# A change to a kernel

A Trainium2 kernel in raw Bass. Each change is traced through the code before it is run; then its result is given, and at the end why.

## The inputs

The reference program's inputs, by name, type and shape:

~~~text
x: float32 [4, 512, 256]
fside_16xSxS_0: float32 [16, 512, 512]
cond_64: float32 [4, 64]
mask_BxS_bk0: bool [4, 512]
mask_BxS_bf1: bool [4, 512]
L0_cond_g_in: float32 [256]
L0_cond_null_attn_bias: float32 [16]
L0_cond_Wq: float32 [256, 1024]
L0_cond_Wkv: float32 [256, 128]
L0_cond_Wo: float32 [1024, 256]
L0_cond_g_out: float32 [256]
L0_ffn_weight: float32 [256, 256]
L1_cond_g_norm: float32 [256]
L1_cond_Wq: float32 [256, 1024]
L1_cond_Wkv: float32 [256, 128]
L1_cond_q_scale: float32 [64]
L1_cond_k_scale: float32 [64]
L1_cond_null_attn_bias: float32 [16]
L1_cond_w0: float32 [1, 256]
L1_cond_b0: float32 [256]
L1_cond_g0: float32 [256]
L1_cond_w1: float32 [256, 256]
L1_cond_b1: float32 [256]
L1_cond_g1: float32 [256]
L1_cond_w2: float32 [256, 16]
L1_cond_b2: float32 [16]
L1_cond_Wout: float32 [1024, 256]
L1_cond_g_out: float32 [256]
L1_ffn_w_router: float32 [256, 8]
L1_ffn_w1: float32 [8, 256, 1024]
L1_ffn_w2: float32 [8, 1024, 256]
L1_ffn_bias: float32 [1, 1, 256]
L2_cond_wt: float32 [8, 256]
L2_cond_wg: float32 [8, 64]
L2_cond_w_gate: float32 [8, 256, 128]
L2_cond_w_up: float32 [8, 256, 128]
L2_cond_w_down: float32 [8, 128, 256]
L2_cond_sw_gate: float32 [256, 256]
L2_cond_sw_up: float32 [256, 256]
L2_cond_sw_down: float32 [256, 256]
L2_ffn_Wr: float32 [256, 8]
L2_ffn_W1: float32 [8, 256, 1024]
L2_ffn_W2: float32 [8, 1024, 256]
L3_cond_g_norm: float32 [256]
L3_cond_Wq: float32 [256, 1024]
L3_cond_Wkv: float32 [256, 128]
L3_cond_q_scale: float32 [64]
L3_cond_k_scale: float32 [64]
L3_cond_null_attn_bias: float32 [16]
L3_cond_w0: float32 [1, 256]
L3_cond_b0: float32 [256]
L3_cond_g0: float32 [256]
L3_cond_w1: float32 [256, 256]
L3_cond_b1: float32 [256]
L3_cond_g1: float32 [256]
L3_cond_w2: float32 [256, 16]
L3_cond_b2: float32 [16]
L3_cond_Wout: float32 [1024, 256]
L3_cond_g_out: float32 [256]
L3_ffn_gate_w: float32 [8, 256]
L3_ffn_w1: float32 [8, 256, 512]
L3_ffn_w2: float32 [8, 512, 256]
L3_ffn_w3: float32 [8, 256, 512]
~~~

## The kernel

This version passes the check below. Parts that the changes do not touch are left out, as marked.

~~~python
from contextlib import ExitStack, contextmanager
import concourse.bass as bass
from concourse import mybir
F32 = mybir.dt.float32
BF16 = mybir.dt.bfloat16
I32 = mybir.dt.int32
U8 = mybir.dt.uint8
ALU = mybir.AluOpType
ACT = mybir.ActivationFunctionType
AX = mybir.AxisListType
ds = bass.ds
P = 128
B, S, D = 4, 512, 256
T = B * S
NT = T // P
QT = S // P
KD = D // P
H, DH = 16, 64
HP = H // 2
E = 8
EPS = 1e-5
NEG = -1e30
# ... lines 23 to 25 left out
class Memory:
    cleared = []
# ... lines 28 to 37 left out
        Memory.cleared = self.semaphores
    def sb(self, name, shape, dt=F32):
        return self.stack.enter_context(self.nc.sbuf_tensor(f"{self.prefix}_{name}", shape, dt, side=self.side))
    def ps(self, name, shape, dt=F32):
        return self.stack.enter_context(self.nc.psum_tensor(f"{self.prefix}_{name}", shape, dt))
    def sem(self, name):
        self.semaphores.append(self.nc.alloc_semaphore(name=f"{self.prefix}_{name}"))
        return self.semaphores[-1]
# ... lines 46 to 64 left out
def inverse_root(pool, c, value, op, constant, summed, n, ready):
    pool.tensor_scalar(value, value, constant, None, op).then_inc(summed, 1)
    pool.wait_ge(summed, n)
    pool.tensor_tensor(value, value, c.minus_half[0:value.shape[0], 0:1].to_broadcast(list(value.shape)), ALU.pow).then_inc(ready, 1)
def row(ap_1d, partitions=P):
    n = ap_1d.shape[0]
    return ap_1d.rearrange("(a n) -> a n", a=1).to_broadcast([partitions, n])
CLEARS = 8
def clear_parts(nc, c, buffers):
    parts = [[] for _ in range(CLEARS)]
    for rows in buffers:
        tiles = rows.shape[0] // P
        for n in range(CLEARS):
            a, b = tiles * n // CLEARS, tiles * (n + 1) // CLEARS
            parts[n].append((rows[P * a:P * b, :].rearrange("(t p) d -> p t d", p=P),
                             c.zero[:, 0:rows.shape[1]].unsqueeze(1).to_broadcast([P, b - a, rows.shape[1]])))
    return parts
def make_constants(nc, c, x, spare, iw):
    with ExitStack() as stack:
        m = Memory(nc, stack, "const")
        filled = m.sem("filled")
        done = m.sem("done")
        zeroed = m.sem("zeroed")
        token_i = m.sb("token_i", [P, 2, NT], I32)
        numbered = m.sem("numbered")
# ... lines 90 to 96 left out
                    iw.load(sp)
        @block.vector
        def _(dve):
            nc.vector.memset(c.zero[:, 0:D], 0.0).then_inc(zeroed, 1)
            nc.vector.memset(c.zero[:, D:W], float(NOWHERE)).then_inc(zeroed, 1)
        @block.gpsimd
        def _(pool):
# ... lines 104 to 112 stand in the diff
                               pattern=[[1, P]], channel_multiplier=-1).then_inc(done, 1)
            for k in range(2):
                pool.iota(token_i[:, k, :], pattern=[[P, NT]], base=k * T, channel_multiplier=1).then_inc(numbered, 1)
            pool.wait_ge(numbered, 2)
            pool.tensor_copy(c.token[:], token_i[:]).then_inc(done, 1)
            pool.wait_ge(done, 6)
            pool.tensor_copy(c.x_rows[:, :, D], c.token[:, 0, :]).then_inc(done, 1)
            pool.wait_ge(done, 7)
            pool.wait_ge(zeroed, 2)
            for n, semaphore in enumerate(c.first_stores):
                pool.dma_start(spare[P * n:P * (n + 1), :], c.zero[:, 0:D]).then_inc(semaphore, 16)
class RelativeWeights:
    def __init__(self, nc, stack, l, w, side=None):
        m = Memory(nc, stack, f"relw{l}", side=side)
        self.w0, self.b0, self.g0, self.b1, self.g1 = (m.sb(n, [P, D]) for n in ("w0", "b0", "g0", "b1", "g1"))
        self.w1, self.w2, self.b2 = m.sb("w1", [P, KD, D]), m.sb("w2", [P, KD, H]), m.sb("b2", [H, 1])
        self.loaded = m.sem("loaded")
        rows = ((self.w0, w["w0"].rearrange("a n -> (a n)")), (self.b0, w["b0"]), (self.g0, w["g0"]), (self.b1, w["b1"]), (self.g1, w["g1"]))
        self.loads = [(dst[:], row(src), self.loaded) for dst, src in rows]
# ... lines 132 to 134 left out
class RelativeBias:
    def __init__(self, nc, c, l, w, rev, stack, banks):
# ... lines 137 to 139 left out
        self.w1, self.w2, self.b2, self.loaded = w.w1, w.w2, w.b2, w.loaded
        self.dist_i, self.dist = m.sb("dist_i", [P, QT], I32), m.sb("dist", [P, QT])
        self.hid, self.act, self.act_t = m.sb("hid", [P, QT, D]), m.sb("act", [P, QT, D]), m.sb("act_t", [P, KD, S])
# ... lines 143 to 146 left out
        self.o_ps = banks[0:H, 0, :]
        names = "dist_made hidden link mv_ready rooting rstd_ready scaled pre_ready act_ready t_ready t_copied h_ready o_ready row_ready".split()
        (self.dist_made, self.hidden, self.link_s, self.mv_ready, self.rooting, self.rstd_ready, self.scaled, self.pre_ready, self.act_ready,
         self.t_ready, self.t_copied, self.h_ready, self.o_ready, self.row_ready) = (m.sem(x) for x in names)
        self.linked = 0
    def link(self, dve, ins):
        self.linked += 1
        ins.then_inc(self.link_s, 1)
        dve.wait_ge(self.link_s, self.linked)
# ... lines 156 to 158 left out
    def distances(self, pool):
        pool.iota(self.dist_i[:], pattern=[[-P, QT]], base=S - 1, channel_multiplier=-1).then_inc(self.dist_made, 1)
# ... lines 161 to 163 left out
    def first_hidden(self, dve):
        dve.wait_ge(self.dist_made, 1)
        self.link(dve, self.nc.vector.tensor_copy(self.dist[:], self.dist_i[:]))
        self.nc.vector.memset(self.out_row[:, S:REV], NEG).then_inc(self.row_ready, 1)
        dve.wait_ge(self.loaded, 16 * 8)
        for t in range(QT):
            self.nc.vector.scalar_tensor_tensor(out=self.hid[:, t, :], in0=self.w0[:], scalar=self.dist[:, t:t + 1], in1=self.b0[:],
                                                op0=ALU.mult, op1=ALU.add).then_inc(self.hidden, 1)
    def second_hidden(self, dve):
        dve.wait_ge(self.h_ready, 1)
        dve.wait_ge(self.act_ready, 1)
        self.nc.vector.tensor_tensor(self.hid[:], self.h_ps, self.b1[:].unsqueeze(1).to_broadcast([P, QT, D]), ALU.add).then_inc(self.hidden, 1)
# ... lines 176 to 183 left out
    def normalise(self, dve, n):
        dve.wait_ge(self.rstd_ready, n + 1)
        for t in range(QT):
            self.nc.vector.tensor_scalar(self.hid[:, t, :], self.hid[:, t, :], self.mv[:, t, 0:1], self.mv[:, t, 1:2],
                                         ALU.subtract, ALU.mult).then_inc(self.scaled, 1)
    def scale(self, dve, n):
        dve.wait_ge(self.scaled, QT * (n + 1))
        g = (self.g0, self.g1)[n]
        self.nc.vector.tensor_tensor(self.hid[:], self.hid[:], g[:].unsqueeze(1).to_broadcast([P, QT, D]), ALU.mult).then_inc(self.pre_ready, 1)
    def copy_turned(self, dve, n):
        dve.wait_ge(self.t_ready, n + 1)
        for k in range(KD):
            self.nc.vector.tensor_copy(self.act_t[:, k, :], self.t_ps[:, k, :]).then_inc(self.t_copied, 1)
    def last_row(self, dve):
        dve.wait_ge(self.o_ready, 1)
        self.nc.vector.tensor_scalar(self.out_row[:, 0:S], self.o_ps, self.b2[:, 0:1], None, ALU.add).then_inc(self.row_ready, 1)
# ... lines 200 to 212 left out
    def product(self, pe):
        pe.wait_ge(self.t_copied, KD)
# ... lines 215 to 218 left out
    def last_product(self, pe):
        pe.wait_ge(self.t_copied, 2 * KD)
        for k in range(KD):
            last = self.nc.tensor.matmul(self.o_ps, self.w2[:, k, :], self.act_t[:, k, :], start=(k == 0), stop=(k == KD - 1))
        last.then_inc(self.o_ready, 1)
NULLS = 2 * DH + H
class InputWeights:
    def __init__(self, nc, l, w, cond, mask, stack):
        m = Memory(nc, stack, f"inw{l}")
        self.w, self.cond, self.mask, self.cosine = w, cond, mask, l != 0
        self.g = m.sb("g", [P, KD])
        self.wkv = m.sb("wkv", [P, KD, NULLS])
        self.wq = m.sb("wq", [P, KD, H * DH])
        self.mask_w = m.sb("mask_w", [P, T // 4], mybir.dt.uint32)
# ... lines 233 to 239 stand in the diff
        sp.dma_start(self.wq[:], w["Wq"].rearrange("(k p) n -> p k n", p=P)).then_inc(loaded, 16)
        sp.dma_start(self.wkv[:, :, 0:2 * DH], w["Wkv"].rearrange("(k p) n -> p k n", p=P)).then_inc(loaded, 16)
        sp.dma_start(self.null_k[:], row(self.cond[0:1, :].rearrange("a d -> (a d)"))).then_inc(loaded, 16)
# ... lines 243 to 250 stand in the diff
        m = Memory(nc, stack, f"outw{l}", side="right")
        self.w_out, self.g_out, self.cond, self.ternary = w_out, g_out, cond, ternary
        self.wo, self.g, self.null_v = m.sb("wo", [P, HP, D]), m.sb("g", [P, D]), m.sb("null_v", [P, 1])
        self.loaded, self.ternary_loaded = m.sem("loaded"), m.sem("ternary_loaded")
        if ternary is not None:
            self.ternary_w = m.sb("ternary_w", [P, KD, D])
    def load(self, sp):
# ... lines 258 to 260 left out
        sp.dma_start(self.g[:], row(self.g_out)).then_inc(self.loaded, 16)
        for n in range(2):
            sp.dma_start(self.null_v[DH * n:DH * (n + 1), :], self.cond[1:2, :].rearrange("a d -> d a")).then_inc(self.loaded, 16)
def attention_inputs(nc, c, l, iw, stack, block, relative=None, combine=None):
    cosine = l != 0
    m = Memory(nc, stack, f"in{l}")
    g, wkv, wq, null_bias, null_k, qs, ks, loaded = iw.g, iw.wkv, iw.wq, iw.null_bias, iw.null_k, iw.qs, iw.ks, iw.loaded
    mask_u = iw.mask_w[:].bitcast(U8)
    nsq, nn = m.sb("nsq", [P, DH]), m.sb("nn", [P, 1])
    stats, mv = m.sb("stats", [P, B, QT, 6]), m.sb("mv", [P, B, QT, 2])
    xn = c.h
    kf, ksq, kn = m.sb("kf", [P, B, QT, DH]), m.sb("ksq", [P, QT, DH]), m.sb("kn", [P, B, QT])
    kdup = [m.sb(f"kdup{n}", [P, QT, 2, DH]) for n in range(2)]
    sq = [m.sb(f"sq{n}", [P, H, DH]) for n in range(2)]
    q_sb = [m.sb(f"q_sb{n}", [P, H, DH]) for n in range(4)] if cosine else None
    qn = m.sb("qn", [P, NT, H])
    x_ps = m.ps("x_ps", [P, KD, S])
    q_ps = [m.ps(f"q_ps{n}", [P, 2, S]) for n in range(2)]
# ... lines 279 to 286 stand in the diff
    (q_ready, q_copied, q_squared, q_kept, qt_ready, qt_copied_a, qt_copied_v, nsn_scaled, nsn_ready) = (m.sem(s) for s in names)
    wide_q = [(b, i) for b in range(B) for i in range(HP)]
    @block.sync
    def _(sp):
        if com is not None:
            com.sync(sp)
        for to, weight, semaphore in rel_loads:
            sp.dma_start(to, weight).then_inc(semaphore, 16)
        if rel is not None:
            rel.store(sp)
    def nulls_of(b, n):
        return c.nsn[:, b, n, :]
    @block.gpsimd
    def _(pool):
# ... lines 301 to 307 stand in the diff
            pool.wait_ge(mv_ready, QT * (b + 1))
            inverse_root(pool, c, mv[:, b, :, 1], ALU.add, EPS, rooting, b + 1, rstd_ready)
        if cosine and com is None:
            null_norm()
        pool.wait_ge(loaded, iw.all_loaded)
        for b in range(B):
            if cosine:
                for j in range(QT):
# ... lines 316 to 322 left out
                    pool.wait_ge(kv_read, 3 * (b + 1))
                    pool.tensor_tensor(nulls_of(b, j), nulls_of(b, j), qn[:, t, :], ALU.mult).then_inc(nsn_scaled, 1)
                    pool.wait_ge(nsn_scaled, t + 1)
                    pool.tensor_tensor(nulls_of(b, j), nulls_of(b, j), null_bias[:], ALU.subtract).then_inc(nsn_ready, 1)
            else:
                if rel is not None and b == 0:
                    rel.distances(pool)
                pool.wait_ge(kv_read, 3 * (b + 1))
                for j in range(QT):
                    pool.tensor_tensor(nulls_of(b, j), nulls_of(b, j), null_bias[:], ALU.subtract).then_inc(nsn_ready, 1)
# ... lines 333 to 336 left out
    def _(dve):
        linked = [0]
        def link(ins):
            linked[0] += 1
            ins.then_inc(link_s, 1)
            dve.wait_ge(link_s, linked[0])
        def null_and_mask():
            dve.wait_ge(loaded, iw.all_loaded)
            if cosine:
                nc.vector.tensor_tensor(nsq[:], null_k[:], null_k[:], ALU.mult).then_inc(link_s, 1)
                nc.vector.scalar_tensor_tensor(out=ks[:], in0=qs[:], scalar=8.0, in1=ks[:], op0=ALU.mult, op1=ALU.mult).then_inc(link_s, 1)
# ... lines 348 to 358 stand in the diff
            flat = wq[:].rearrange("p k (h d) -> p (k h) d", d=DH)
            pair = null_k[:].unsqueeze(1).to_broadcast([P, H, DH])
            for k in range(KD):
                link(nc.vector.scalar_tensor_tensor(out=sq[k][:], in0=flat[:, H * k:H * (k + 1), :], scalar=-1.0 if cosine else -DH ** -0.5, in1=pair,
                                                    op0=ALU.mult, op1=ALU.mult))
                nc.vector.tensor_reduce(wkv[:, k, 2 * DH:], sq[k][:], AX.X, ALU.add).then_inc(wn_ready, 1)
        def statistics(b):
# ... lines 366 to 369 left out
            for t in range(QT):
                nc.vector.bn_stats(stats[:, b, t, :], c.x[:, QT * b + t, :]).then_inc(link_s, 1)
            linked[0] += QT
            dve.wait_ge(link_s, linked[0])
            for t in range(QT):
                nc.vector.bn_aggr(mv[:, b, t, :], stats[:, b, t, :]).then_inc(mv_ready, 1)
        def normalise(b):
            dve.wait_ge(rstd_ready, b + 1)
            for t in range(QT):
                nc.vector.tensor_scalar(xn[:, QT * b + t, :], c.x[:, QT * b + t, :], mv[:, b, t, 0:1], mv[:, b, t, 1:2],
                                        ALU.subtract, ALU.mult).then_inc(xn_ready, 1)
        def square_keys(b):
            dve.wait_ge(kv_read, 3 * (b + 1))
            link(nc.vector.tensor_tensor(ksq[:], kf[:, b, :, :], kf[:, b, :, :], ALU.mult))
            nc.vector.tensor_reduce(kn[:, b, :], ksq[:], AX.X, ALU.add).then_inc(k_summed, 1)
            dve.wait_ge(k_summed, b + 1)
        def keys(b):
            dve.wait_ge(kv_read, 3 * (b + 1))
# ... lines 388 to 390 left out
            if b >= 2:
                dve.wait_ge(kt_ready, b - 1)
            for n in range(2):
                if cosine:
                    nc.vector.tensor_tensor(kdup[b % 2][:, :, n, :], kf[:, b, :, :], ks[:].unsqueeze(1).to_broadcast([P, QT, DH]), ALU.mult).then_inc(kdup_ready, 1)
                else:
                    nc.vector.tensor_scalar(kdup[b % 2][:, :, n, :], kf[:, b, :, :], DH ** -0.5, None, ALU.mult).then_inc(kdup_ready, 1)
        def sum_q(t):
            dve.wait_ge(q_squared, t + 1)
            nc.vector.tensor_reduce(qn[:, t, :], sq[t % 2][:], AX.X, ALU.add).then_inc(q_summed, 1)
        def keep_q(t):
            dve.wait_ge(q_copied, t + 1)
            dve.wait_ge(q_root, t + 1)
            nc.vector.tensor_tensor(q_sb[t % 4][:], q_sb[t % 4][:], qn[:, t, :].unsqueeze(2).to_broadcast([P, H, DH]), ALU.mult).then_inc(q_kept, 1)
        def take_qt(n):
            b, i = wide_q[n]
            dve.wait_ge(q_ready, n + 1)
            nc.vector.tensor_copy(c.qt[:, i, S * b:S * (b + 1)], q_ps[n // 2 % 2][:, n % 2, :]).then_inc(qt_copied_v, 1)
# ... lines 409 to 632 left out
def attention(nc, c, l, bias_of, causal_select, ow, clears):
    cosine = l != 0
    ORDER = (0, 3, 1, 2)
    TOGETHER = (4, 2, 1, 1)
    NG = HP * QT
    ROUND = QT * B
    units = [(B * (QT * i + j) + b, i, q, b, TOGETHER[q]) for i in range(HP) for j, q in enumerate(ORDER) for b in range(0, B, TOGETHER[q])]
    NU = len(units)
    last_of = [max(u for u in range(NU) if units[u][0] // B == G) for G in range(NG)]
    group_after = {u: G for G, u in enumerate(last_of)}
    turns = []
    for u in range(NU + 3):
        if u < NU:
# ... lines 646 to 651 stand in the diff
        if cosine:
            bias = [[m.sb(f"bias{n}{hh}", [P, S]) for hh in range(2)] for n in range(2)]
        else:
# ... lines 655 to 671 stand in the diff
        def bias_ap(i, q, hh):
            return bias[i % 2][hh][:, P * (QT - 1 - q):S] if cosine else bias[i % 2][hh][q][:]
        def turn_of(u):
            return turn_number["unit", u]
        def turn_of_sums(G):
            return turn_number["sums", G]
        def item(u, hh, k):
            first, _, _, _, n = units[u]
            return 2 * first + n * hh + k + 1
        def items(u, hh):
            return item(u, hh, units[u][4] - 1)
        def turned_tile(e, blocks):
            return t_ps[e % 2][:, :, 0:blocks, :].rearrange("p n c s -> p c n s")
        def pt_and_turned(u):
            _, _, q, _, n = units[u]
            blocks = 2 * n * (q + 1)
            return pt[u % 4][:, 0:P * blocks].rearrange("p (c n s) -> p c n s", n=2, s=DH), turned_tile(turn_of(u), blocks)
# ... lines 689 to 693 left out
        def taken_by_vector(u):
            _, _, q, b, n = units[u]
            return q == 0 or b // n % 2 == 1
        @block.sync
        def _(sp):
            if cosine:
                sp.wait_ge(c.band_stored[l], 16)
            for i in range(HP):
                if i >= 2:
                    sp.wait_ge(s_read, 2 * ROUND * (i - 1))
                if i == 2:
                    ow.load(sp)
                if cosine:
                    for hh in range(2):
                        sp.dma_start(bias[i % 2][hh][:], bias_of(i, hh)).then_inc(bias_loaded[i % 2][0], 16)
                else:
                    for q in ORDER:
                        for hh in range(2):
                            sp.dma_start(bias[i % 2][hh][q][:], bias_of(i, hh, q)).then_inc(bias_loaded[i % 2][q], 16)
                for dst, src in clears[i] if clears else ():
                    sp.dma_start(dst, src).then_inc(c.rows_cleared[l], 16)
        @block.gpsimd
        def _(pool):
            def select(i, q):
                if causal_select:
                    pool.wait_ge(bias_loaded[i % 2][q], 32 * (i // 2 + 1))
                    for hh in range(2):
# ... lines 721 to 733 stand in the diff
                pool.wait_ge(rinv_ready, G + 1)
                if G:
                    pool.wait_ge(turned, 2 * (turn_of_sums(G - 1) + 1))
                pool.tensor_copy(rexp[:], group_ap(rinv, G).unsqueeze(3).to_broadcast([P, B, 2, DH])).then_inc(rexp_ready, 1)
                pool.tensor_tensor(group_ap(c.p_null, G), group_ap(c.p_null, G), group_ap(rinv, G), ALU.mult).then_inc(null_out, 1)
            pool.wait_ge(null_out, NG)
        @block.vector
        def _(dve):
            def largest(u):
                first, i, q, b, n = units[u]
                keys = P * (q + 1)
                if b == 0:
                    if causal_select:
                        dve.wait_ge(bias_ready, 2 * (first // B + 1))
                    elif first % ROUND == 0:
                        dve.wait_ge(bias_loaded[i % 2][0], 32 * (i // 2 + 1))
                for hh in range(2):
                    h = 2 * i + hh
# ... lines 752 to 760 stand in the diff
                e = turn_of(u)
                dve.wait_ge(turned, 2 * (e + 1))
                if u >= 4:
                    dve.wait_ge(pv_done, u - 3)
                nc.vector.tensor_copy(*pt_and_turned(u)).then_inc(t_copied[e % 2], 1)
            def invert(G):
                dve.wait_ge(sum_ready, G + 1)
                nc.vector.reciprocal(group_ap(rinv, G), group_ap(rsum, G)).then_inc(rinv_ready, 1)
            def put_out(G):
                i, q = group(G)
                e = turn_of_sums(G)
# ... lines 772 to 778 stand in the diff
                    largest(u + 1)
                if u - 5 in group_after:
                    put_out(group_after[u - 5])
                if 2 <= u < NU + 2 and taken_by_vector(u - 2):
                    take_pt(u - 2)
                if u - 2 in group_after:
                    invert(group_after[u - 2])
            dve.wait_ge(out_ready, NG)
        @block.scalar
        def _(a):
            def exponentials(u):
                first, i, q, b, n = units[u]
                keys = P * (q + 1)
                for hh in range(2):
                    h = 2 * i + hh
                    for k in range(n):
                        a.wait_ge(s_read, item(u, hh, k))
                        if u >= 4 and hh == 0 and k == 0:
                            a.wait_ge(turned, 2 * (turn_of(u - 4) + 1))
                        at = slice(keys * k, keys * (k + 1))
                        nc.scalar.activation(pr[u % 4][:, hh, at], sc[u % 4][:, hh, at], ACT.Exp, scale=-1.0, bias=nmax[:, b + k, q, h:h + 1],
                                             accum_out=rsum[:, b + k, q, h:h + 1]).then_inc(p_ready, 1)
            def null_keys(G):
                a.wait_ge(null_less, G + 1)
                nc.scalar.activation(group_ap(c.p_null, G), group_ap(c.p_null, G), ACT.Exp).then_inc(null_ready, 1)
            def take_pt(u):
                e = turn_of(u)
                a.wait_ge(turned, 2 * (e + 1))
                if u >= 4:
                    a.wait_ge(pv_done, u - 3)
                nc.scalar.activation(*pt_and_turned(u), ACT.Copy).then_inc(t_copied[e % 2], 1)
# ... lines 810 to 818 stand in the diff
                if u in group_after:
                    null_keys(group_after[u])
                if 2 <= u < NU + 2 and not taken_by_vector(u - 2):
                    take_pt(u - 2)
                if u - 4 in group_after:
                    take_rb(group_after[u - 4])
        @block.tensor
        def _(pe):
            def scores(u):
                first, i, q, b, n = units[u]
                keys = P * (q + 1)
                for hh in range(2):
                    d = slice(DH * hh, DH * (hh + 1))
# ... lines 832 to 845 stand in the diff
                _, _, q, _, n = units[u]
                e = turn_of(u)
                if e >= 2:
                    pe.wait_ge(t_copied[e % 2], e // 2)
                for hh in range(2):
                    for k in range(n):
                        pe.wait_ge(p_ready, item(u, hh, k))
                        for kb in range(q + 1):
                            for half in range(2):
                                d = slice(DH * half, DH * (half + 1))
                                at = P * ((q + 1) * k + kb)
                                last = nc.tensor.transpose(t_ps[e % 2][:, half, (q + 1) * (n * hh + k) + kb, :], pr[u % 4][d, hh, at:at + P], c.ident[d, d])
                                if hh == 1 and k == n - 1 and kb == q:
                                    last.then_inc(turned, 1)
            def turn_sums(G):
                e = turn_of_sums(G)
                pe.wait_ge(t_copied[e % 2], e // 2)
                pe.wait_ge(rexp_ready, G + 1)
                for b in range(B):
                    for n in range(2):
                        d = slice(DH * n, DH * (n + 1))
                        last = nc.tensor.transpose(t_ps[e % 2][:, n, b, :], rexp[d, b, :, :].rearrange("p n d -> p (n d)"), c.ident[d, d])
                        if b == B - 1:
                            last.then_inc(turned, 1)
            def values(u):
                first, _, q, b, n = units[u]
                e = turn_of(u)
                pe.wait_ge(t_copied[e % 2], e // 2 + 1)
                if b == 0 and u:
                    pe.wait_ge(out_ready, first // B)
# ... lines 876 to 881 left out
                last.then_inc(pv_done, 1)
# ... lines 883 to 893 left out
def attention_output(nc, c, l, ow, later, stack, block, next_part, inputs):
    m = Memory(nc, stack, f"out{l}", side="right")
    wo, g, null_v, loaded = ow.wo, ow.g, ow.null_v, ow.loaded
# ... lines 897 to 903 left out
    cleared, cols_ready, nw_ready, nw_copied = (m.sem(x) for x in ("cleared", "cols_ready", "nw_ready", "nw_copied"))
    pn_ready, pn_copied, y_ready, centred, h_ready, link_s = (m.sem(x) for x in ("pn_ready", "pn_copied", "y_ready", "centred", "h_ready", "link"))
# ... lines 906 to 956 left out
    def _(dve):
        linked = [0]
        def link(ins):
            linked[0] += 1
            ins.then_inc(link_s, 1)
            dve.wait_ge(link_s, linked[0])
# ... lines 963 to 980 left out
        for n in range(2):
            rows = slice(DH * n, DH * (n + 1))
# ... lines 983 to 1040 left out
class TernaryLinear:
# ... lines 1042 to 1044 left out
        self.w, self.loaded, self.w_t = ow.ternary_w, ow.ternary_loaded, m.sb("w_t", [P, KD, D])
# ... lines 1046 to 1049 left out
        self.s_ps = self.y_ps[:, 0, 0:1]
# ... lines 1051 to 1078 left out
    def vector_second(self, dve):
        nc, w, part, scale = self.nc, self.w, self.part, self.scale
        ROUND = 12582912.0
        linked = [0]
        def link(ins):
            linked[0] += 1
            ins.then_inc(self.link_s, 1)
            dve.wait_ge(self.link_s, linked[0])
# ... lines 1087 to 1092 left out
    def add_half(self, dve, b, n):
        at = slice(QT * b + 2 * n, QT * b + 2 * n + 2)
        dve.wait_ge(self.y_ready, 2 * b + n + 1)
        self.nc.vector.scalar_tensor_tensor(out=self.c.x[:, at, :], in0=self.y_ps[:], scalar=self.scale[:, 0:1], in1=self.c.x[:, at, :],
                                            op0=ALU.mult, op1=ALU.add).then_inc(self.x_ready, 1)
# ... lines 1098 to 1103 left out
    def tensor_first(self, pe):
        pe.wait_ge(self.part_ready, 1)
        self.nc.tensor.matmul(self.s_ps, self.c.ones_f[:], self.part[:], start=True, stop=True).then_inc(self.sum_ready, 1)
# ... lines 1107 to 1133 left out
    def tensor_after(self, pe, b):
        self.half(pe, b, 1)
    def tensor_last(self, pe):
        pass
class Shared:
    pass
def shared(nc, stack):
# ... lines 1141 to 1147 stand in the diff
    c.xt = c.xt_flat[:, 0:KD * T].rearrange("p (k t) -> p k t", k=KD)
    c.copy_rows = c.xt_flat[:, 0:2 * QT * W].rearrange("p (t d) -> p t d", d=W)
    c.two_xt = c.xt_flat[:, 2 * QT * W:].rearrange("p (n k s) -> p n k s", n=2, k=KD)
    c.token = m.sb("token", [P, 2, NT])
    c.zero = m.sb("zero", [P, W])
    c.x_loaded, c.rows_cleared = [m.sem(f"x_loaded{b}") for b in range(B)], {l: m.sem(f"rows_cleared{l}") for l in (0, 1)}
    c.band_stored = {l: m.sem(f"band_stored{l}") for l in (1, 3)}
    c.rev_stored = {l: m.sem(f"rev_stored{l}") for l in (1, 3)}
    return c
def output_memory(nc, stack, c, l):
    m = Memory(nc, stack, f"mem{l}", side="right")
    c.p_null = m.sb("p_null", [P, B, QT, H])
    c.qt = m.sb("qt", [P, HP, T])
    c.out_t = c.qt
def attention_memory(nc, stack, c, l):
    m = Memory(nc, stack, f"mem{l}k", side="right")
    c.kt = m.sb("kt", [P, B, S])
    c.v = m.sb("v", [P, NT, DH])
    c.kmask = m.sb("kmask", [P, B, S], BF16)
    c.nsn = m.sb("nsn", [P, B, QT, H])
def band_bias(band):
    def bias_of(i, hh):
        return band[i * 2 + hh, :, :]
# ... lines 1171 to 1177 left out
        self.rows = E * self.span
class RouterWeights:
    def __init__(self, nc, stack, mx, w_router, cond=None, w_cond=None, side=None):
# ... lines 1181 to 1183 left out
        self.loaded, self.conditioned = m.sem("loaded"), cond is not None
# ... lines 1185 to 1190 left out
        self.all_loaded = 16 * len(self.loads)
class Router:
# ... lines 1193 to 1196 left out
        self.src_rows, self.src, self.xt_of, self.copy_rows, self.number, self.cleared = src_rows, src_rows[:, :, 0:D], xt_of, copy_rows, number, cleared
        self.ahead, self.wr, self.wr_rows, self.loaded = ahead, rw.wr, rw.wr_rows, rw.loaded
# ... lines 1199 to 1205 left out
        self.chosen, self.earlier = m.sb("chosen", [P, E]), m.sb("earlier", [P, B, E])
        self.sel, self.sel_b = m.sb("sel", [P, NT + 1, E], BF16), m.sb("sel_b", [P, B, E], BF16)
        self.desc_i, self.desc = m.sb("desc_i", [P, E], I32), m.sb("desc", [P, E])
        self.base_i, self.base = m.sb("base_i", [P, E], I32), m.sb("base", [P, E])
# ... lines 1210 to 1226 left out
    def link(self, dve, ins):
        self.linked += 1
        ins.then_inc(self.link_s, 1)
        dve.wait_ge(self.link_s, self.linked)
# ... lines 1231 to 1254 left out
    def pool(self, pool, b):
        pool.wait_ge(self.pos_ready, b + 1)
        for k in range(self.mx.top):
            if k:
                pool.wait_ge(self.doubled, 2 * (b + 1))
            for t in range(QT * b, QT * (b + 1)):
                rows = self.copy_rows[:, QT * (b % self.copies) + t % QT, :] if k else self.src_rows[:, t, :]
# ... lines 1262 to 1344 left out
    def vector_ahead(self, dve, b):
        V, mx, lg, tmp, red, largest = self.nc.vector, self.mx, self.lg, self.tmp, self.red, self.largest
        at = slice(QT * b, QT * (b + 1))
# ... lines 1348 to 1379 left out
    def vector(self, dve, b):
        V, mx = self.nc.vector, self.mx
        at = slice(QT * b, QT * (b + 1))
        rank = self.r_ps[:, 0:QT, :]
        base = self.base[:].unsqueeze(1).to_broadcast([P, QT, E])
# ... lines 1385 to 1442 left out
def experts_by_capacity(nc, c, mx, cw, sorted_rows, expert_rows, r, func, bias=None, later=(), ahead=(), inputs=None):
# ... lines 1444 to 1446 left out
    with ExitStack() as stack:
# ... lines 1448 to 1459 left out
        (xt_ready, xt_copied, h_ready, hid_ready, y_ready, y_copied, bias_loaded, prepared, idx_copied) = (m.sem(x) for x in names)
# ... lines 1461 to 1463 left out
        R = E // 2
        YT = max(CT // 2, 1)
        x_rows = sorted_rows[0:mx.rows, :].rearrange("(e t p) d -> e p t d", e=E, p=P)
        @block.sync
        def _(sp):
# ... lines 1469 to 1481 left out
            with sp.Fori(0, R - 1) as i:
                for n in range(2):
                    done = sp.to_reg(i * (2 * YT) + YT * (n + 1) + 1)
# ... lines 1485 to 1494 left out
        def _(pool):
# ... lines 1496 to 1499 left out
            with pool.Fori(0, R) as i:
                for n in range(2):
                    for y in range(YT):
                        done = pool.to_reg(i * (2 * YT) + YT * n + y + 1 + 1)
# ... lines 1504 to 1595 left out
        self.loaded, self.wd_loaded = m.sem("loaded"), m.sem("wd_loaded")
# ... lines 1597 to 1602 left out
def experts_by_tile(nc, c, mx, tw, sorted_rows, expert_rows, r, ahead=()):
    F = mx.hidden
    FC = F // P
    G = 4
    wa, wb, wd = tw.wa, tw.wb, tw.wd
    with ExitStack() as stack:
# ... lines 1609 to 1623 left out
        R = mx.tiles // G
        stored, stored_0 = zip(*(m.pool_dma_sem(f"stored{n}", R) for n in range(G)))
        names = "xt_ready xt_copied ab_ready act_ready lin_ready hid_ready ht_ready ht_copied y_ready y_copied idx_copied".split()
        (xt_ready, xt_copied, ab_ready, act_ready, lin_ready, hid_ready, ht_ready, ht_copied, y_ready, y_copied, idx_copied) = (m.sem(x) for x in names)
# ... lines 1628 to 1630 left out
        def _(sp):
            def load(t, n):
                at = sp.value_load(r.tile[0:1, ds(t, 1)], min_val=0, max_val=E * T // P - 1)
# ... lines 1634 to 1638 left out
            with sp.Fori(0, R - 1) as i:
                for n in range(G):
                    turned = sp.to_reg(i * G + n + 1)
# ... lines 1642 to 1647 left out
        def _(pool):
            with pool.Fori(0, R) as i:
                for n in range(G):
                    done = pool.to_reg(i * G + n + 1)
# ... lines 1652 to 1757 left out
class Combine:
# ... lines 1759 to 1762 left out
        self.rows = [m.sb(f"rows{b}", [P, mx.top, QT, D]) for b in range(B)]
        self.loaded = [m.sem(f"loaded{b}") for b in range(B)]
# ... lines 1765 to 1769 left out
    def vector(self, dve, b):
        top = self.mx.top
        dve.wait_ge(self.loaded[b], 16 * top)
        for k in range(top):
            if k:
                dve.wait_ge(self.half_added, QT * (b + 1))
            for t in range(QT):
                at = QT * b + t
# ... lines 1778 to 1783 left out
        self.wgu, self.wd, self.loaded = m.sb("wgu", [P, KD, 2, D]), m.sb("wd", [P, KD, D]), m.sem("loaded")
# ... lines 1785 to 1791 left out
        self.wgu, self.wd, self.loaded = weights.wgu, weights.wd, weights.loaded
# ... lines 1793 to 2012 left out
def build(nc, d, out):
# ... lines 2014 to 2023 left out
    Memory.cleared, Memory.pool_dma_semaphores = [], {}
    with ExitStack() as stack:
# ... lines 2026 to 2029 left out
        done = {n: scratch(f"expert_{n}", [mx.top * T, D]) for n, mx in mixtures.items()}
# ... lines 2031 to 2037 left out
        def input_weights(l, stack):
            g, mask = ("g_in", "mask_BxS_bk0") if l == 0 else ("g_norm", "mask_BxS_bf1")
# ... lines 2040 to 2054 left out
        def cleared(l):
# ... lines 2056 to 2059 left out
                both = m.ps("both", [P, 2 * QT + 1, E])
# ... lines 2061 to 2164 left out
~~~

## The check

Each version is built for the chip and then run in the instruction-level simulator with its race detector on. The run must end, and the outputs must be finite and agree with the reference within bounds. A version can fail by a data race, a semaphore race, a deadlock, NaN or inf, wrong values, a read of memory that it has not written, or a refusal by the build. The simulator fills memory that was never written with NaN and refuses most reads of bytes that still belong to an earlier tile.

## Change 1, to the kernel above

~~~diff
--- before.py
+++ after.py
@@ -104,9 +104,14 @@
             pool.memset(c.ident[:], 0.0).then_inc(filled, 1)
             pool.memset(c.before[:], 1.0).then_inc(filled, 1)
             pool.memset(c.ones_b[:], 1.0).then_inc(done, 1)
+            pool.memset(c.lead[:], 0.0).then_inc(filled, 1)
             pool.memset(c.ones_f[:], 1.0).then_inc(done, 1)
             pool.memset(c.minus_half[:], -0.5).then_inc(done, 1)
-            pool.wait_ge(filled, 2)
+            pool.wait_ge(filled, 3)
+            for n in range(2):
+                pool.affine_select(out=c.lead[:], in_=c.lead[:], compare_op=ALU.not_equal, fill=1.0, base=-DH * n,
+                                   pattern=[[0, P]], channel_multiplier=1).then_inc(filled, 1)
+                pool.wait_ge(filled, 4 + n)
             pool.affine_select(out=c.ident[:], in_=c.ident[:], compare_op=ALU.not_equal, fill=1.0, base=0,
                                pattern=[[-1, P]], channel_multiplier=1).then_inc(done, 1)
             pool.affine_select(out=c.before[:], in_=c.before[:], compare_op=ALU.is_gt, fill=0.0, base=0,
@@ -233,7 +238,7 @@
         self.null_bias, self.null_k = m.sb("null_bias", [P, H]), m.sb("null_k", [P, DH])
         self.qs, self.ks = m.sb("qs", [P, DH]), m.sb("ks", [P, DH])
         self.loaded = m.sem("loaded")
-        self.all_loaded = 16 * (7 + (2 if self.cosine else 0))
+        self.all_loaded = 16 * (6 + (2 if self.cosine else 0))
     def load(self, sp):
         w, loaded = self.w, self.loaded
         sp.dma_start(self.g[:], w["g"].rearrange("(k p) -> p k", p=P)).then_inc(loaded, 16)
@@ -243,8 +248,7 @@
         if self.cosine:
             sp.dma_start(self.qs[:], row(w["q_scale"])).then_inc(loaded, 16)
             sp.dma_start(self.ks[:], row(w["k_scale"])).then_inc(loaded, 16)
-        for n in range(2):
-            sp.dma_start(self.mask_w[DH * n:DH * n + 1, :], self.mask.rearrange("b s -> (b s)").rearrange("(a n) -> a n", a=1)).then_inc(loaded, 16)
+        sp.dma_start(self.mask_w[:], row(self.mask.rearrange("b s -> (b s)"))).then_inc(loaded, 16)
         sp.dma_start(self.null_bias[:], row(w["null_attn_bias"])).then_inc(loaded, 16)
 class OutputWeights:
     def __init__(self, nc, l, w_out, g_out, cond, stack, ternary=None):
@@ -279,8 +283,8 @@
     qt_ps = m.ps("qt_ps", [P, HP, P])
     rel, rel_loads = relative(stack, qt_ps[:].rearrange("p h s -> p (h s)").rearrange("p (k s) -> p k s", k=KD)) if relative is not None else (None, [])
     com = combine(stack) if combine is not None else None
-    names = "cleared link xn_ready xt_ready xt_copied kv_ready kv_read kdup_ready kt_ready kt_copied wn_ready".split()
-    (cleared, link_s, xn_ready, xt_ready, xt_copied, kv_ready, kv_read, kdup_ready, kt_ready, kt_copied, wn_ready) = (m.sem(s) for s in names)
+    names = "link xn_ready xt_ready xt_copied kv_ready kv_read kdup_ready kt_ready kt_copied wn_ready".split()
+    (link_s, xn_ready, xt_ready, xt_copied, kv_ready, kv_read, kdup_ready, kt_ready, kt_copied, wn_ready) = (m.sem(s) for s in names)
     names = "mv_ready rooting rstd_ready null_summed null_floored null_root k_summed k_floored k_root q_summed q_floored q_root".split()
     (mv_ready, rooting, rstd_ready, null_summed, null_floored, null_root, k_summed, k_floored, k_root, q_summed, q_floored, q_root) = (m.sem(s) for s in names)
     names = "q_ready q_copied q_squared q_kept qt_ready qt_copied_a qt_copied_v nsn_scaled nsn_ready".split()
@@ -301,7 +305,6 @@
         def null_norm():
             pool.wait_ge(null_summed, 1)
             inverse_root(pool, c, nn[:], ALU.max, 1e-24, null_floored, 1, null_root)
-        pool.memset(c.kmask[:], 0.0).then_inc(cleared, 1)
         if com is not None:
             null_norm()
         for b in range(B):
@@ -348,11 +351,7 @@
                 linked[0] += 2
                 dve.wait_ge(link_s, linked[0])
                 nc.vector.tensor_reduce(nn[:], nsq[:], AX.X, ALU.add).then_inc(null_summed, 1)
-            dve.wait_ge(cleared, 1)
-            for n in range(2):
-                at = slice(DH * n, DH * n + 1)
-                link(nc.vector.tensor_scalar(c.kmask[at, :, :], mask_u[at, :].rearrange("a (b s) -> a b s", b=B), 1.0, -NEG,
-                                             ALU.subtract, ALU.mult))
+            link(nc.vector.tensor_scalar(c.kmask[:], mask_u.rearrange("p (b s) -> p b s", b=B), 1.0, -NEG, ALU.subtract, ALU.mult))
             if cosine:
                 dve.wait_ge(null_root, 1)
                 link(nc.vector.scalar_tensor_tensor(out=null_k[:], in0=null_k[:], scalar=nn[:, 0:1], in1=ks[:], op0=ALU.mult, op1=ALU.mult))
@@ -646,6 +645,14 @@
             turns.append(("unit", u))
         if u - 2 in group_after:
             turns.append(("sums", group_after[u - 2]))
+    POOL_MASKED = (0, 1, 2) if cosine else ()
+    BM = 4
+    RB = 1 if cosine else 2
+    PER_ROUND = NU // HP
+    POOL_MASKED_AT = ((), (5, 6, 7, 8), (), (PER_ROUND,))
+    MASKED_WITHIN = ((), (), (9, 10), ())
+    masked_units = [u for u in range(NU) if units[u][2] in POOL_MASKED]
+    masked_number = {u: n for n, u in enumerate(masked_units)}
     turn_number = {turn: e for e, turn in enumerate(turns)}
     with ExitStack() as stack:
         m = Memory(nc, stack, f"att{l}")
@@ -655,17 +662,18 @@
             bias = [[[m.sb(f"bias{n}{hh}{q}", [P, P * (q + 1)]) for q in range(QT)] for hh in range(2)] for n in range(2)]
         sc = [c.h_flat[:, 2 * S * n:2 * S * (n + 1)].rearrange("p (h s) -> p h s", h=2) for n in range(4)]
         pr = [m.sb(f"pr{n}", [P, 2, S]) for n in range(4)]
+        bm = [m.sb(f"bm{n}", [P, 2, S]) for n in range(BM if POOL_MASKED else 0)]
         pt = [m.sb(f"pt{n}", [P, 2 * S]) for n in range(4)]
         nmax, rsum, rinv = (m.sb(x, [P, B, QT, H]) for x in ("nmax", "rsum", "rinv"))
         rexp = m.sb("rexp", [P, B, 2, DH])
-        rb_sb = [m.sb(f"rb_sb{n}", [P, B, P]) for n in range(2)]
+        rb_sb = [m.sb(f"rb_sb{n}", [P, B, P]) for n in range(RB)]
         s_ps = [m.ps(f"s_ps{n}", [P, S]) for n in range(3)]
         t_ps = [m.ps(f"t_ps{n}", [P, 2, 2 * QT, DH]) for n in range(2)]
         o_ps = m.ps("o_ps", [P, B, P])
         bias_loaded = [[m.sem(f"bias_loaded{n}{q}") for q in range(1 if cosine else QT)] for n in range(2)]
-        names = ("bias_ready s_ready s_read p_ready turned pv_done null_less null_ready sum_ready rinv_ready rexp_ready "
+        names = ("bias_ready masked s_ready s_read p_ready turned pv_done null_less null_ready sum_ready rinv_ready rexp_ready "
                  "out_ready null_out").split()
-        (bias_ready, s_ready, s_read, p_ready, turned, pv_done, null_less, null_ready, sum_ready, rinv_ready, rexp_ready,
+        (bias_ready, masked, s_ready, s_read, p_ready, turned, pv_done, null_less, null_ready, sum_ready, rinv_ready, rexp_ready,
          out_ready, null_out) = (m.sem(x) for x in names)
         t_copied = [m.sem(f"t_copied{n}") for n in range(2)]
         block = stack.enter_context(nc.Block())
@@ -721,13 +729,36 @@
                         diag = bias[i % 2][hh][q][:, P * q:P * (q + 1)]
                         pool.affine_select(out=diag, in_=diag, compare_op=ALU.is_ge, fill=NEG, base=0,
                                            pattern=[[-1, P]], channel_multiplier=1).then_inc(bias_ready, 1)
+            def mask_bias(u):
+                first, i, q, b, n = units[u]
+                keys = P * (q + 1)
+                if causal_select:
+                    pool.wait_ge(bias_ready, 2 * (first // B + 1))
+                elif first % ROUND == 0:
+                    pool.wait_ge(bias_loaded[i % 2][0], 32 * (i // 2 + 1))
+                if masked_number[u] >= BM:
+                    pool.wait_ge(s_read, items(masked_units[masked_number[u] - BM], 1))
+                for hh in range(2):
+                    out = bm[masked_number[u] % BM][:, hh, 0:keys * n].rearrange("p (b n) -> p b n", b=n)
+                    pool.tensor_tensor(out, bias_ap(i, q, hh).unsqueeze(1).to_broadcast([P, n, keys]), c.kmask[:, b:b + n, 0:keys],
+                                       ALU.add).then_inc(masked, 1)
+            def mask_ahead(G, which):
+                for u in which[G % QT]:
+                    if PER_ROUND * (G // QT) + u < NU:
+                        mask_bias(PER_ROUND * (G // QT) + u)
             for q in ORDER[0:2]:
                 select(0, q)
+            if POOL_MASKED:
+                mask_bias(0)
             for G in range(NG):
                 if G + 2 < NG:
                     select(*group(G + 2))
+                if POOL_MASKED:
+                    mask_ahead(G, POOL_MASKED_AT)
                 pool.wait_ge(s_read, 2 * B * (G + 1))
                 pool.tensor_tensor(group_ap(c.p_null, G), group_ap(nmax, G), group_ap(c.nsn, G), ALU.subtract).then_inc(null_less, 1)
+                if POOL_MASKED:
+                    mask_ahead(G, MASKED_WITHIN)
                 pool.wait_ge(null_ready, G + 1)
                 pool.wait_ge(p_ready, 2 * B * (G + 1))
                 pool.tensor_tensor(group_ap(rsum, G), group_ap(rsum, G), group_ap(c.p_null, G), ALU.add).then_inc(sum_ready, 1)
@@ -752,9 +783,12 @@
                     dve.wait_ge(s_ready, 2 * u + hh + 1)
                     if u >= 4:
                         dve.wait_ge(p_ready, items(u - 4, hh))
+                    if u in masked_number:
+                        dve.wait_ge(masked, 2 * masked_number[u] + hh + 1)
                     for k in range(n):
                         at = slice(keys * k, keys * (k + 1))
-                        nc.vector.tensor_tensor_reduce(sc[u % 4][:, hh, at], s_ps[(2 * u + hh) % 3][:, at], bias_ap(i, q, hh), -1.0,
+                        add = bm[masked_number[u] % BM][:, hh, at] if u in masked_number else bias_ap(i, q, hh)
+                        nc.vector.tensor_tensor_reduce(sc[u % 4][:, hh, at], s_ps[(2 * u + hh) % 3][:, at], add, -1.0,
                                                        c.nsn[:, b + k, q, h:h + 1], ALU.add, ALU.min,
                                                        nmax[:, b + k, q, h:h + 1]).then_inc(s_read, 1)
             def take_pt(u):
@@ -772,7 +806,7 @@
                 dve.wait_ge(t_copied[e % 2], e // 2 + 1)
                 dve.wait_ge(pv_done, last_of[G] + 1)
                 nc.vector.tensor_tensor(c.out_t[:, i, :].rearrange("p (b q s) -> p b q s", b=B, q=QT)[:, :, q, :],
-                                        o_ps[:], rb_sb[G % 2][:], ALU.mult).then_inc(out_ready, 1)
+                                        o_ps[:], rb_sb[G % RB][:], ALU.mult).then_inc(out_ready, 1)
             largest(0)
             for u in range(NU + 5):
                 if u + 1 < NU:
@@ -810,9 +844,9 @@
             def take_rb(G):
                 e = turn_of_sums(G)
                 a.wait_ge(turned, 2 * (e + 1))
-                if G >= 2:
-                    a.wait_ge(out_ready, G - 1)
-                nc.scalar.activation(rb_sb[G % 2][:].rearrange("p c (n s) -> p c n s", n=2), turned_tile(e, B), ACT.Copy).then_inc(t_copied[e % 2], 1)
+                if G >= RB:
+                    a.wait_ge(out_ready, G - RB + 1)
+                nc.scalar.activation(rb_sb[G % RB][:].rearrange("p c (n s) -> p c n s", n=2), turned_tile(e, B), ACT.Copy).then_inc(t_copied[e % 2], 1)
             for u in range(NU + 4):
                 if u < NU:
                     exponentials(u)
@@ -832,14 +866,15 @@
                     bank = 2 * u + hh
                     if bank >= 3:
                         pe.wait_ge(s_read, items((bank - 3) // 2, (bank - 3) % 2))
-                    nc.tensor.matmul(s_ps[bank % 3][:, 0:keys * n].rearrange("p (b n) -> p b n", b=n), c.ones_b[d, :], c.kmask[d, b:b + n, 0:keys],
-                                     start=True, stop=False)
+                    if u not in masked_number:
+                        nc.tensor.matmul(s_ps[bank % 3][:, 0:keys * n].rearrange("p (b n) -> p b n", b=n), c.lead[d, :], c.kmask[d, b:b + n, 0:keys],
+                                         start=True, stop=False)
                 for k in range(n):
                     tok = slice(S * (b + k) + P * q, S * (b + k) + P * (q + 1))
                     for hh in range(2):
                         d = slice(DH * hh, DH * (hh + 1))
                         last = nc.tensor.matmul(s_ps[(2 * u + hh) % 3][:, keys * k:keys * (k + 1)], c.qt[d, i, tok], c.kt[d, b + k, 0:keys],
-                                                start=False, stop=(k == n - 1))
+                                                start=u in masked_number, stop=u in masked_number or k == n - 1)
                         if k == n - 1:
                             last.then_inc(s_ready, 1)
             def turn(u):
@@ -1141,7 +1176,7 @@
     c = Shared()
     m = Memory(nc, stack, "all")
     c.ident, c.ones_f, c.minus_half = m.sb("ident", [P, P]), m.sb("ones_f", [P, P]), m.sb("minus_half", [P, 1])
-    c.before, c.ones_b = m.sb("before", [P, P], BF16), m.sb("ones_b", [P, P], BF16)
+    c.before, c.ones_b, c.lead = m.sb("before", [P, P], BF16), m.sb("ones_b", [P, P], BF16), m.sb("lead", [P, P], BF16)
     c.x_rows, c.h_flat, c.xt_flat = m.sb("x", [P, NT, W]), m.sb("h", [P, NT * W]), m.sb("xt", [P, 2 * QT * W + 2 * KD * S])
     c.h_rows = c.h_flat[:].rearrange("p (t d) -> p t d", d=W)
     c.x, c.h = c.x_rows[:, :, 0:D], c.h_rows[:, :, 0:D]
~~~

### Trace

**Step 1. The hunks in order.**
- Constants: memset of `c.lead`, two selects into it, `filled` waited to 3, 4, 5.
- `InputWeights`: one 128-row mask DMA replaces two one-row DMAs; `all_loaded` uses 6 instead of 7.
- `attention_inputs`: semaphore `cleared` and the Pool memset of `c.kmask` go; one DVE instruction fills all 128 partitions of `c.kmask`.
- `attention` tables: `POOL_MASKED`, `BM`, `RB`, `masked_number`.
- Memory: 4 `bm` tiles if cosine, `rb_sb` cut to 1 if cosine, semaphore `masked`.
- Pool: `mask_bias`, `mask_ahead`. DVE: wait on `masked`, operand `add`, `rb_sb[G % RB]`. ScalarE: `take_rb` waits by `RB`.
- PE: mask matmul uses `c.lead`, skipped for masked units, whose score matmuls start their own groups.
- `shared`: `c.lead`, bf16 [128,128].

**Step 2. Is `c.lead` right and ordered?** The `filled` increments are ident, before, lead: 3. The wait for 3 precedes the selects. Select n=0 takes the count to 4, waited; n=1 takes it to 5, waited. The Pool rule about cores without a wait is respected. The predicate value is p − 64n, filled with 1.0 where zero, so rows 0 and 64 are ones. `done` before `wait_ge(done, 6)` still gets ones_b, ones_f, minus_half, ident, before, token: 6. Pool has waited for both selects in its own stream; the printed part ends well before attention.

**Step 3. Load count.** DMAs on `loaded`: g, wq, wkv, null_k, mask, null_bias = 6, plus qs and ks if cosine. The constant agrees. The destination is [128,512] uint32, the source 2048 mask bytes broadcast, and a source may repeat.

**Step 4. Who writes `c.kmask`?** DVE waits for `loaded`, then writes [128,4,512] from `mask_u`, 2048 bytes per partition. Value 1 gives 0, value 0 gives −1e30. All partitions are written, so the memset and its wait leave together. `link` adds one increment and waits for its own running total, so later link waits stay aligned. With rows all alike, the product `lead[d,:]` by `kmask[d]` keeps one row, 0 or 64, and yields the mask once. With `ones_b` it would have been 64 times; the change to `lead` covers this, and non-cosine layers use it for every unit.

**Step 5. Unit numbering.** Per i: u0 is q0 with n=4; u1–4 are q3; u5–6 are q1 with n=2; u7–10 are q2. So NU=88 and PER_ROUND=11. Masked units are 0,5,6,7,8,9,10, seven per round. Pool produces 0 at the start, 5–8 at G%4=1, 9–10 within G%4=2, and 11 at G%4=3. That is ascending, matching `masked_number`. At G=31 the index is 77+11=88, refused by `< NU`. DVE waits 2·number+hh+1; total 112 increments.

**Step 6. Is `bm` reused safely?** `items(u,1)` = 2·first+2n, the s_read count after that whole unit. u8 (number 4) waits for u0: 8. u9 (number 5) waits for u5: first=8, n=2, hence 20. For the middle trip i=3, u=41 is number 25 and waits for number 21, unit 33, the round's q0 unit. Both halves have been read each time. Widths: 4·128, 2·256, 384, at most 512. Layout is b-major with stride keys, as DVE's `at` slices it. The operands are all SBUF, legal on GpSimd.

**Step 7. Can Pool read a bias tile that SP overwrites?** The reload for i=2 waits s_read ≥ 32, all reads of round 0. Each masked read of DVE waited on `masked`, which follows Pool's read. That orders Pool before the DMA. Pool itself waits `bias_loaded` at u=0, 11, 22, with later units of the round following on its own queue.

**Step 8. Deadlock between Pool and DVE?** DVE needs u5 at iteration 4. Pool reaches G=1 after `rinv_ready` for G0, given at iteration 2, which needs only `largest(3)`. `invert(G1)` is at iteration 6, after `largest(7)`, whose mask was made at G=1. `invert(G2)` is at iteration 8, after `largest(9)`; u9 and u10 were made before Pool waits for that inverse. u11 is needed at iteration 10; Pool reaches G=3 after iteration 8, and its slot wait is for u7. The cycle stays open in round 0, and round i has the same shape: numbers 7i+1 to 7i+4 wait at latest for unit 11i.

**Step 9. Does RB=1 close a loop?** `take_rb(G)` now waits out_ready ≥ G. The tightest case is G=4 (u11): ScalarE iteration 15, while `put_out(3)` is at DVE iteration 15, after `largest(16)`. `largest(16)` needs p_ready of u12, exponentials already issued, and mask of u16, made at G=5 after `invert(4)` at iteration 13. It also needs scores(16). PE's turn of u15 is two turns after sums(4) and needs `take_rb(4)`. A loop would need turn(15) before scores(16) with scores no more than level with turns; the PE main loop is left out. Yet values(11) already waits for `put_out(3)`, hence scores(16) precedes values(11) in the passing order. Turn(15) before scores(16) would mean scores barely leads; the exact order is unseen. For u5/u6 and u7–10 groups there is an iteration of slack. Overwrite is closed by `a.wait_ge(out_ready, G - RB + 1)`.

**Step 10. PSUM flags.** Masked units issue n matmuls with start=True into disjoint columns of one bank. The Trainium skill's PSUM page says first_mm clears bits, not data; nothing accumulates afterwards, so earlier columns survive. Both banks are waited through `s_read` before either loop writes, since that wait sits outside the new `if`. q3 units keep start=True on the mask and start=False after.

**Step 11. Values.** Score + (bias + mask) replaces (mask + score) + bias. Sums reach about −2e30, finite in fp32; unmasked positions add zero.

**Step 12. Space, cosine.** W is unprinted; take 257. x, h, xt: 16448+16448+16416=49312. Constants, token and zero: about 2952. p_null, qt: 66560. kt, v, kmask, nsn: 17408. Attention: bias 8192, pr 16384, bm 16384, pt 16384, three statistics 3072, rexp 2048, rb 2048 = 64512. Output weights: 8192+1024+4, with ternary 2048 more. The totals are 209964, or 212012 with ternary. The SBUF page leaves about 208 KiB. It fits by about 2,900 or 800 bytes, before padding and unseen prefetched weights. Non-cosine attention takes 62464, only 2048 less than cosine now. The margin is thin and the sum cannot be completed.

**Step 13. Weighing.** Semaphore counts, masks and reuse agree. The riskiest new access is Pool's write into `bm`, closed by `pool.wait_ge(s_read, items(masked_units[masked_number[u] - BM], 1))`. The leading residual risk is a build refusal for space, then a hang through `RB` = 1 in the unseen PE order. The forecast is a pass.

Verdict before the run: it passes the check (chance of passing: 77 in 100).

### Result

The version passed the check. It also gave the right result on a Trainium2 chip.

## Why change 1 passed

A near version failed with a data race:

~~~text
RaceCondition: Serialization hazard (Pool instruction with Q7 core 4 writing SBUF partitions 64-79 then Pool instruction with Q7 core 0 writing SBUF partitions 64-79): the earlier instruction is Pool instruction #10 and engine Pool is only synchronized with Pool instructions through #8 when the current instruction issues; two Q7 cores both reading, or both writing, the same 16 SBUF partitions at the same time can corrupt data and hang the Pool engine (seen on trn2 hardware). Make the Pool engine wait for the earlier instruction's completion before it issues the current one.
Earlier instruction:
[cut]
~~~

From that version to this one (the hunks that bear on the fault; 2 others are left out):

~~~diff
--- before.py
+++ after.py
@@ -110,7 +110,7 @@
             pool.wait_ge(filled, 3)
             for n in range(2):
-                rows = c.lead[DH * n:DH * (n + 1), :]
-                pool.affine_select(out=rows, in_=rows, compare_op=ALU.not_equal, fill=1.0, base=0,
-                                   pattern=[[0, P]], channel_multiplier=1).then_inc(done, 1)
+                pool.affine_select(out=c.lead[:], in_=c.lead[:], compare_op=ALU.not_equal, fill=1.0, base=-DH * n,
+                                   pattern=[[0, P]], channel_multiplier=1).then_inc(filled, 1)
+                pool.wait_ge(filled, 4 + n)
             pool.affine_select(out=c.ident[:], in_=c.ident[:], compare_op=ALU.not_equal, fill=1.0, base=0,
                                pattern=[[-1, P]], channel_multiplier=1).then_inc(done, 1)
@@ -650,5 +650,6 @@
     RB = 1 if cosine else 2
     PER_ROUND = NU // HP
-    POOL_MASKED_AT = ((), (5, 6, 7, 8), (), (9, 10, PER_ROUND))
+    POOL_MASKED_AT = ((), (5, 6, 7, 8), (), (PER_ROUND,))
+    MASKED_WITHIN = ((), (), (9, 10), ())
     masked_units = [u for u in range(NU) if units[u][2] in POOL_MASKED]
     masked_number = {u: n for n, u in enumerate(masked_units)}
@@ -754,7 +755,9 @@
                     select(*group(G + 2))
                 if POOL_MASKED:
-                    mask_ahead(G)
+                    mask_ahead(G, POOL_MASKED_AT)
                 pool.wait_ge(s_read, 2 * B * (G + 1))
                 pool.tensor_tensor(group_ap(c.p_null, G), group_ap(nmax, G), group_ap(c.nsn, G), ALU.subtract).then_inc(null_less, 1)
+                if POOL_MASKED:
+                    mask_ahead(G, MASKED_WITHIN)
                 pool.wait_ge(null_ready, G + 1)
                 pool.wait_ge(p_ready, 2 * B * (G + 1))
~~~

Two places could most easily have broken. The first is the build of `c.lead`. Both selects now take `out=c.lead[:]` from partition 0, with `base=-DH * n` picking row 0 or 64. So core k keeps the same 16 partitions as in the full-height memsets still in flight, and `pool.wait_ge(filled, 4 + n)` orders the selects.

The near version used `rows = c.lead[DH * n:DH * (n + 1), :]`. For n = 1 the operand starts at partition 64, so core 0 writes 64-79. `pool.wait_ge(filled, 3)` covers the memset of `c.lead`, likely the #8 of the message. It does not cover the later memsets of `c.ones_f` and `c.minus_half`; the last is likely #10, whose core 4 writes 64-79. The hazard goes by partitions, though the buffers differ. That rule is the message's, with cores counted from the operand's start.

The second is slot order. With `(9, 10, PER_ROUND)` at G = 3, Pool needs the inverse of G = 2 first. Vector issues that after `largest(9)`, which waits for the mask of u9: a cycle by the code, not run. `MASKED_WITHIN` makes u9 and u10 at G = 2, before `rinv_ready` is awaited.

The trace in hindsight. The forecast was right. Step 8 closed the deadlock risk with correct numbers. Step 2 checked the two selects and the counts, but not the in-flight memsets of `c.ones_f` and `c.minus_half` beside them, nor the start partition, on which the near failure turned.
Step 9 is false in "u7–10 groups there is an iteration of slack": for G = 3 ScalarE takes at 14 and `put_out(2)` is at 11, three iterations.
Step 10 is false for q3 units in "Both banks are waited through `s_read` before either loop writes": the hh = 0 mask matmul is issued before the hh = 1 wait.
Step 9 rested on the unseen PE loop and step 12 on a guessed W and unseen weights; the pass settles that the build fits and `RB` = 1 does not hang.

To carry over. When a Pool instruction on a partition slice joins full-height Pool instructions, count its cores from the slice's start and check that earlier ones on those partitions are waited for, whatever their buffer. When Pool makes tiles ahead for Vector, check that no tile is made behind a wait on a Vector result issued after that tile's use.
